# A change to a kernel

A Trainium2 kernel in Tile for eight cores. Each change is traced through the code before it is run; then its result is given, and at the end why.

## The inputs

From the reference program:

~~~python
kernel_name = 'mk_perceiver_d1_seqx_r4_82156e'
~~~

The reference program's inputs, by name, type and shape, before any split over the cores:

~~~text
x: bfloat16 [64, 32, 256]
ctx_1024: bfloat16 [64, 257, 256]
L0_xattn_Wk: bfloat16 [256, 256]
L0_xattn_Wv: bfloat16 [256, 256]
L0_xattn_bv: bfloat16 [256]
L0_xattn_Wq: bfloat16 [256, 256]
L0_xattn_bq: bfloat16 [256]
L0_xattn_Wo: bfloat16 [256, 256]
L0_xattn_bo: bfloat16 [256]
L0_attn_w_qkv: bfloat16 [256, 3072]
L0_attn_w_gate: bfloat16 [256, 1024]
L0_attn_w_out: bfloat16 [1024, 256]
L0_ffn_gate_w: bfloat16 [8, 256]
L0_ffn_w1: bfloat16 [8, 1024, 256]
L0_ffn_w2: bfloat16 [8, 256, 1024]
L0_ffn_w3: bfloat16 [8, 1024, 256]
~~~

## The kernel

This version passes the check below.

~~~python
import numpy as np
import ml_dtypes
from concourse import mybir
from concourse.libnrt import PhysicalAddress
from concourse.replica_groups import get_dma_mask_from_physical, logical_to_physical_core_id
BF = mybir.dt.bfloat16
F32 = mybir.dt.float32
U32 = mybir.dt.uint32
ACT = mybir.ActivationFunctionType
OP = mybir.AluOpType
AX = mybir.AxisListType
GROUPS = [list(range(8))]
ALL = ("core_a", "core_b", "hbm")
EPS = 1e-5
CAP = 128
def input_shard_spec():
    return {
        "x": (ALL, None, None),
        "ctx_1024": (ALL, None, None),
        "L0_ffn_w1": (ALL, None, None),
        "L0_ffn_w2": (ALL, None, None),
        "L0_ffn_w3": (ALL, None, None),
    }
def _constants():
    p = np.arange(128)
    eye = (p[:, None] == p[None, :])
    batch_of = (p[:, None] // 32 == np.arange(4)[None, :])
    causal = (p[:, None] // 32 == p[None, :] // 32) & (p[:, None] <= p[None, :])
    before = p[:, None] < p[None, :]
    slots = np.broadcast_to(np.arange(1, 2 * CAP + 1)[None, :], (128, 2 * CAP))
    experts = np.broadcast_to(np.arange(8)[None, :], (128, 8))
    early = np.concatenate([eye, batch_of], axis=1)
    late = np.concatenate([causal, before, np.ones((128, 128)), slots, experts], axis=1)
    return early.astype(ml_dtypes.bfloat16), late.astype(ml_dtypes.bfloat16)
def kernel(tc, ins, outs):
    nc = tc.nc
    pe, dve, act, pool = nc.tensor, nc.vector, nc.scalar, nc.gpsimd
    out = outs[0]
    early_np, late_np = _constants()
    early_d = nc.inline_tensor(early_np, name="early_consts")
    late_d = nc.inline_tensor(late_np, name="late_consts")
    with tc.sbuf_pool(name="sb", bufs=1) as sb, \
            tc.sbuf_pool(name="wk", bufs=2) as wk, \
            tc.psum_pool(name="ps", bufs=6) as ps, \
            tc.psum_pool(name="pt", bufs=2) as pt, \
            tc.manual_schedule(engines={mybir.EngineType.PE, mybir.EngineType.Activation, mybir.EngineType.DVE}):
        def bank(name):
            return ps.tile([128, 512], F32, name=name, tag="mm")
        def tbank(name):
            return pt.tile([128, 1024], BF, name=name, tag="tp")
        early = sb.tile([128, 132], BF, name="early")
        late = sb.tile([128, 3 * 128 + 2 * CAP + 8], BF, name="late")
        xin = sb.tile([128, 2, 256], BF, name="xin")
        wq = sb.tile([128, 2, 256], BF, name="wq")
        wk_ = sb.tile([128, 2, 256], BF, name="wkx")
        wv = sb.tile([128, 2, 256], BF, name="wv")
        wo = sb.tile([128, 2, 256], BF, name="wo")
        rows = sb.tile([1, 3, 256], BF, name="rows")
        ctx = [sb.tile([128, 4, 2, 256], BF, name=f"ctx{t}") for t in range(2)]
        cl = [sb.tile([4, 256], BF, name=f"cl{t}") for t in range(2)]
        gw = sb.tile([8, 256], BF, name="gw")
        wqkv = [sb.tile([128, 2, 1024], BF, name=f"wqkv{c}") for c in range(3)]
        wgate = sb.tile([128, 2, 1024], BF, name="wgate")
        wout = sb.tile([128, 8, 256], BF, name="wout")
        w1 = sb.tile([128, 8, 256], BF, name="w1")
        w3 = sb.tile([128, 8, 256], BF, name="w3")
        w2 = sb.tile([128, 2, 1024], BF, name="w2")
        def two(ap):
            return ap.rearrange("(a p) d -> p a d", p=128)
        ld = nc.sync.dma_start
        def load_ctx(b, q):
            q(out=ctx[b // 4][:, b % 4], in_=ins["ctx_1024"][b, 0:256, :].rearrange("(k p) d -> p k d", p=128))
        sc = act.dma_start
        ld(out=xin[:], in_=two(ins["x"][:].rearrange("b t d -> (b t) d")))
        sc(out=early[:], in_=early_d[:])
        ld(out=wq[:], in_=two(ins["L0_xattn_Wq"][:]))
        sc(out=wk_[:], in_=two(ins["L0_xattn_Wk"][:]))
        load_ctx(0, ld)
        sc(out=rows[:, 0, :], in_=ins["L0_xattn_bq"][:].unsqueeze(0))
        load_ctx(1, ld)
        for t in range(2):
            sc(out=cl[t][:], in_=ins["ctx_1024"][4 * t:4 * t + 4, 256, :])
        load_ctx(2, ld)
        load_ctx(3, sc)
        ld(out=wo[:], in_=two(ins["L0_xattn_Wo"][:]))
        ld(out=wv[:], in_=two(ins["L0_xattn_Wv"][:]))
        ld(out=rows[:, 1, :], in_=ins["L0_xattn_bv"][:].unsqueeze(0))
        ld(out=rows[:, 2, :], in_=ins["L0_xattn_bo"][:].unsqueeze(0))
        for b in range(4, 8):
            load_ctx(b, ld)
        for c in range(2):
            ld(out=wqkv[c][:], in_=two(ins["L0_attn_w_qkv"][:, 1024 * c:1024 * c + 1024]))
        ld(out=late[:], in_=late_d[:])
        ld(out=wqkv[2][:], in_=two(ins["L0_attn_w_qkv"][:, 2048:3072]))
        ld(out=wgate[:], in_=two(ins["L0_attn_w_gate"][:]))
        ld(out=gw[:], in_=ins["L0_ffn_gate_w"][:])
        ld(out=wout[:], in_=two(ins["L0_attn_w_out"][:]))
        ld(out=w1[:], in_=two(ins["L0_ffn_w1"][0]))
        ld(out=w3[:], in_=two(ins["L0_ffn_w3"][0]))
        ld(out=w2[:], in_=two(ins["L0_ffn_w2"][0]))
        ident = early[:, 0:128]
        batch_of = early[:, 128:132]
        causal = late[:, 0:128]
        before = late[:, 128:256]
        ones = late[:, 256:384]
        slots = late[:, 384:384 + 2 * CAP]
        experts = late[:, 384 + 2 * CAP:]
        causal4 = causal.unsqueeze(1).to_broadcast([128, 4, 128])
        warm = sb.tile([128, 512], BF, name="warm")
        dve.memset(warm[:], 0.0)
        one_row = sb.tile([1, 128], BF, name="one_row")
        dve.memset(one_row[:], 1.0)
        neg_half = sb.tile([128, 1], F32, name="neg_half")
        dve.memset(neg_half[:], -0.5)
        vv = sb.tile([128, 2, 16, 65], BF, name="vv")
        dve.memset(vv[:, :, :, 64:65], 1.0)
        everys = [sb.tile([128, 8, 2, 128], BF, name=f"every{dh}") for dh in range(2)]
        identf = sb.tile([128, 128], F32, name="identf")
        def keep_warm(n, rhs):
            wp = bank("warm_ps")
            for i in range(n):
                pe.matmul(wp[:], warm[:, 0:128], rhs, start=True, stop=True)
        def stats(src, tag):
            mv = sb.tile([128, 2], F32, name=f"mv_{tag}")
            rs = sb.tile([128, 1], F32, name=f"rs_{tag}")
            st = sb.tile([128, 6], F32, name=f"st_{tag}")
            dve.bn_stats(st[:], src)
            dve.bn_aggr(mv[:], st[:])
            dve.tensor_scalar(rs[:], mv[:, 1:2], EPS, None, op0=OP.add)
            pool.tensor_tensor(rs[:], rs[:], neg_half[:], op=OP.pow)
            return mv, rs
        def normalize(dst, src, mv, rs):
            dve.tensor_scalar(dst, src, mv[:, 0:1], rs[:], op0=OP.subtract, op1=OP.mult)
        def transpose_tok(src, dst, tag, copy):
            tb = tbank(f"tb_{tag}")
            for h in range(2):
                pe.transpose(tb[:, h * 128:h * 128 + 128], src[:, h * 128:h * 128 + 128], ident)
            copy(dst, tb[:, 0:256].rearrange("p (h t) -> p h t", h=2))
        amat = sb.tile([128, 2, 256], BF, name="amat")
        mmat = sb.tile([128, 2, 256], BF, name="mmat")
        woT = sb.tile([128, 2, 256], BF, name="woT")
        qb = sb.tile([128, 2], F32, name="qb")
        crow = sb.tile([1, 256], BF, name="crow")
        cb = sb.tile([128, 256], BF, name="cb")
        cols = sb.tile([128, 4], BF, name="cols")
        xc = sb.tile([128, 2, 256], F32, name="xc")
        x1 = sb.tile([128, 2, 256], F32, name="x1")
        x2 = sb.tile([128, 2, 256], F32, name="x2")
        ctxT = [sb.tile([128, 2, 4, 257], BF, name=f"ctxT{t}") for t in range(2)]
        xnT = [sb.tile([128, 2, 128], BF, name=f"xnT{t}") for t in range(2)]
        qT = [sb.tile([128, 2, 128], BF, name=f"qT{t}") for t in range(2)]
        pr = [sb.tile([128, 257], BF, name=f"pr{t}") for t in range(2)]
        pl = [sb.tile([128, 4], BF, name=f"pl{t}") for t in range(2)]
        sm = [sb.tile([128, 1], F32, name=f"sm{t}") for t in range(2)]
        rc = [sb.tile([128, 1], F32, name=f"rc{t}") for t in range(2)]
        pT = [sb.tile([128, 2, 128], BF, name=f"pT{t}") for t in range(2)]
        plT = [sb.tile([4, 128], BF, name=f"plT{t}") for t in range(2)]
        oT = [sb.tile([128, 2, 128], BF, name=f"oT{t}") for t in range(2)]
        def fold_qk():
            amat_ps = bank("amat_ps")
            for dh in range(2):
                for eh in range(2):
                    pe.matmul(amat_ps[:, dh * 256:dh * 256 + 256], wq[:, eh, dh * 128:dh * 128 + 128], wk_[:, eh, :], start=(eh == 0), stop=(eh == 1))
            act.copy(amat[:], amat_ps[:].rearrange("p (a d) -> p a d", a=2))
        def bias_cols(j):
            col_ps = bank(f"col_ps{j}")
            for eh in range(2):
                pe.matmul(col_ps[:, eh:eh + 1], rows[0:1, j, eh * 128:eh * 128 + 128], one_row[0:1, 0:1], start=True, stop=True)
            act.copy(cols[:, 2 * j:2 * j + 2], col_ps[:, 0:2])
        def fold_bq():
            qb_ps = bank("qb_ps")
            for dh in range(2):
                for eh in range(2):
                    pe.matmul(qb_ps[:, dh:dh + 1], wk_[:, eh, dh * 128:dh * 128 + 128], cols[:, eh:eh + 1], start=(eh == 0), stop=(eh == 1))
            act.copy(qb[:], qb_ps[:, 0:2])
        def transpose_wo():
            tb = tbank("woT")
            for eh in range(2):
                for fh in range(2):
                    pe.transpose(tb[:, eh * 256 + fh * 128:eh * 256 + fh * 128 + 128], wo[:, fh, eh * 128:eh * 128 + 128], ident)
            act.copy(woT[:], tb[:, 0:512].rearrange("p (a d) -> p a d", a=2))
        def fold_vo():
            mmat_ps = bank("mmat_ps")
            for dh in range(2):
                for eh in range(2):
                    pe.matmul(mmat_ps[:, dh * 256:dh * 256 + 256], wv[:, eh, dh * 128:dh * 128 + 128], woT[:, eh, :], start=(eh == 0), stop=(eh == 1))
            act.copy(mmat[:], mmat_ps[:].rearrange("p (a d) -> p a d", a=2))
            crow_ps = bank("crow_ps")
            for eh in range(2):
                pe.matmul(crow_ps[0:1, 0:256], cols[:, 2 + eh:3 + eh], woT[:, eh, :], start=(eh == 0), stop=False)
            pe.matmul(crow_ps[0:1, 0:256], one_row[0:1, 0:1], rows[0:1, 2, :], start=False, stop=True)
            act.copy(crow[:], crow_ps[0:1, 0:256])
        def bias_rows():
            cb_ps = bank("cb_ps")
            pe.matmul(cb_ps[:, 0:256], one_row[0:1, :], crow[:], start=True, stop=True)
            act.copy(cb[:], cb_ps[:, 0:256])
            for t in range(2):
                pool.tensor_tensor(xc[:, t], xin[:, t], cb[:], op=OP.add)
        def queries(t):
            q_ps = bank(f"q_ps{t}")
            for oh in range(2):
                for dh in range(2):
                    pe.matmul(q_ps[:, oh * 128:oh * 128 + 128], amat[:, dh, oh * 128:oh * 128 + 128], xnT[t][:, dh, :], start=(dh == 0), stop=(dh == 1))
            for oh in range(2):
                dve.tensor_scalar(qT[t][:, oh, :], q_ps[:, oh * 128:oh * 128 + 128], qb[:, oh:oh + 1], 1.0 / 16.0, op0=OP.add, op1=OP.mult)
        def last_keys():
            tb = tbank("clT")
            for t in range(2):
                for dh in range(2):
                    pe.transpose(tb[:, (t * 2 + dh) * 4:(t * 2 + dh) * 4 + 4], cl[t][:, dh * 128:dh * 128 + 128], ident[0:4, 0:4])
            for t in range(2):
                act.copy(ctxT[t][:, :, :, 256], tb[:, t * 8:t * 8 + 8].rearrange("p (h b) -> p h b", h=2))
        def context(t, b2):
            tb = tbank(f"ctxT{t}{b2}")
            tv = tb[:].rearrange("p (h b k) -> p h b k", h=2, b=2)
            for bi in range(2):
                for kt in range(2):
                    for dh in range(2):
                        pe.transpose(tv[:, dh, bi, kt * 128:kt * 128 + 128], ctx[t][:, 2 * b2 + bi, kt, dh * 128:dh * 128 + 128], ident)
            for dh in range(2):
                eng = dve.tensor_copy if dh == 0 else act.copy
                eng(ctxT[t][:, dh, 2 * b2:2 * b2 + 2, 0:256], tv[:, dh])
        def softmax(t):
            sp = bank(f"s_ps{t}")
            for b in range(4):
                for dh in range(2):
                    pe.matmul(sp[32 * b:32 * b + 32, 0:257], qT[t][:, dh, 32 * b:32 * b + 32], ctxT[t][:, dh, b, :], start=(dh == 0), stop=(dh == 1), tile_position=(0, 32 * b))
            nm = wk.tile([128, 1], F32, name=f"nm{t}", tag=f"nm{t}")
            dve.tensor_reduce(nm[:], sp[:, 0:257], axis=AX.X, op=OP.max, negate=True)
            act.activation(pr[t][:], sp[:, 0:257], ACT.Exp, bias=nm[:], scale=1.0, accum_out=sm[t][:])
            dve.tensor_tensor(pl[t][:], batch_of, pr[t][:, 256:257].to_broadcast([128, 4]), op=OP.mult)
            dve.reciprocal(rc[t][:], sm[t][:])
        def probs(t):
            tb = tbank(f"pT{t}")
            for kt in range(2):
                pe.transpose(tb[:, kt * 128:kt * 128 + 128], pr[t][:, kt * 128:kt * 128 + 128], ident)
            pe.transpose(tb[0:4, 256:384], pl[t][:], ident)
            dve.tensor_copy(pT[t][:], tb[:, 0:256].rearrange("p (k t) -> p k t", k=2))
            act.copy(plT[t][:], tb[0:4, 256:384])
        def gather(t):
            o_ps = bank(f"o_ps{t}")
            for dh in range(2):
                pe.matmul(o_ps[:, dh * 128:dh * 128 + 128], cl[t][:, dh * 128:dh * 128 + 128], plT[t][:], start=True, stop=False, skip_group_check=True)
                for b in range(4):
                    for kt in range(2):
                        pe.matmul(o_ps[:, dh * 128 + 32 * b:dh * 128 + 32 * b + 32], ctx[t][:, b, kt, dh * 128:dh * 128 + 128], pT[t][:, kt, 32 * b:32 * b + 32], start=False, stop=(kt == 1), skip_group_check=True)
            act.copy(oT[t][:], o_ps[:, 0:256].rearrange("p (h t) -> p h t", h=2))
        def project(t):
            a_ps = bank(f"a_ps{t}")
            for dh in range(2):
                pe.matmul(a_ps[:, 0:256], oT[t][:, dh, :], mmat[:, dh, :], start=(dh == 0), stop=(dh == 1))
            dve.scalar_tensor_tensor(x1[:, t], a_ps[:, 0:256], rc[t][:], xc[:, t], op0=OP.mult, op1=OP.add)
        gg = sb.tile([128, 2, 16, 64], BF, name="gg")
        xbT = [sb.tile([128, 2, 128], BF, name=f"xbT{t}") for t in range(2)]
        qk = [sb.tile([128, 8, 2, 128], BF, name=f"qk{t}") for t in range(2)]
        og = [sb.tile([128, 16, 64], BF, name=f"og{t}") for t in range(2)]
        ogT = [sb.tile([128, 8, 128], BF, name=f"ogT{t}") for t in range(2)]
        ams = {}
        def features(t, j2):
            f_ps = bank(f"f_ps{t}{j2}")
            for ji in range(2):
                j = 2 * j2 + ji
                for s in range(2):
                    for dh in range(2):
                        pe.matmul(f_ps[:, (2 * ji + s) * 128:(2 * ji + s) * 128 + 128], wqkv[s][:, dh, j * 128:j * 128 + 128], xbT[t][:, dh, :], start=(dh == 0), stop=(dh == 1))
            ex = wk.tile([128, 512], BF, name=f"ex{t}{j2}", tag="ex", bufs=4)
            act.activation(ex[:], f_ps[:], ACT.Exp)
            dve.tensor_scalar(ex[:], ex[:], 1.0, None, op0=OP.min)
            dve.scalar_tensor_tensor(qk[t][:, 2 * j2:2 * j2 + 2].rearrange("p j s t -> p (j s t)"), f_ps[:], 1.0, ex[:], op0=OP.add, op1=OP.max)
        def values(t, c):
            v_ps = bank(f"v_ps{t}{c}")
            for dh in range(2):
                pe.matmul(v_ps[:], xbT[t][:, dh, :], wqkv[2][:, dh, 512 * c:512 * c + 512], start=(dh == 0), stop=(dh == 1))
            act.copy(vv[:, t, 8 * c:8 * c + 8, 0:64], v_ps[:].rearrange("p (h d) -> p h d", h=8))
        def gates(t, c):
            g_ps = bank(f"g_ps{t}{c}")
            for dh in range(2):
                pe.matmul(g_ps[:], xbT[t][:, dh, :], wgate[:, dh, 512 * c:512 * c + 512], start=(dh == 0), stop=(dh == 1))
            act.activation(gg[:, t, 8 * c:8 * c + 8, :], g_ps[:].rearrange("p (h d) -> p h d", h=8), ACT.Tanh, scale=0.5)
        def scores(t, g):
            ats = [bank(f"at_ps{t}{g}{q}") for q in range(2)]
            for q in range(2):
                for i in range(4):
                    j = 4 * g + i
                    pe.matmul(ats[q][:, i * 128:i * 128 + 128], qk[t][64 * q:64 * q + 64, j, 1, :], qk[t][64 * q:64 * q + 64, j, 0, :], start=True, stop=True)
                am = wk.tile([128, 4, 128], BF, name=f"am{t}{g}{q}", tag=f"am{q}", bufs=2)
                dve.tensor_tensor(am[:], ats[q][:].rearrange("p (h t) -> p h t", h=4), causal4, op=OP.mult)
                ams[t, g, q] = am
        def mix(t, g):
            ogv = og[t][:].rearrange("p (g i q) d -> p g q i d", g=2, q=2)
            ggv = gg[:, t].rearrange("p (g i q) d -> p g q i d", g=2, q=2)
            nvs = []
            for q in range(2):
                n_ps = bank(f"n_ps{t}{g}{q}")
                nv = n_ps[:, 0:260].rearrange("p (h d) -> p h d", h=4)
                for i in range(4):
                    pe.matmul(nv[:, i, :], ams[t, g, q][:, i, :], vv[:, t, 8 * g + 2 * i + q, :], start=True, stop=True)
                nvs.append(nv)
            for q in range(2):
                nv = nvs[q]
                dn = wk.tile([128, 4], F32, name=f"dn{t}{g}{q}", tag="dn")
                dve.tensor_scalar(dn[:], nv[:, :, 64], 2.0, 2e-6, op0=OP.mult, op1=OP.add)
                og1 = wk.tile([128, 4, 64], BF, name=f"og1{t}{g}{q}", tag="og1")
                dve.scalar_tensor_tensor(og1[:], ggv[:, g, q], 1.0, nv[:, :, 0:64], op0=OP.add, op1=OP.mult)
                rd = wk.tile([128, 4], F32, name=f"rd{t}{g}{q}", tag="rd")
                dve.reciprocal(rd[:], dn[:])
                pool.tensor_tensor(ogv[:, g, q], og1[:], rd[:].unsqueeze(2).to_broadcast([128, 4, 64]), op=OP.mult)
        def flip(t, half):
            ogf = og[t][:].rearrange("p h d -> p (h d)")
            tb = tbank(f"ogT{t}{half}")
            for kt in range(4):
                pe.transpose(tb[:, kt * 128:kt * 128 + 128], ogf[:, (4 * half + kt) * 128:(4 * half + kt) * 128 + 128], ident)
            act.copy(ogT[t][:, 4 * half:4 * half + 4], tb[:, 0:512].rearrange("p (k t) -> p k t", k=4))
        def output(t):
            y_ps = bank(f"y_ps{t}")
            for kt in range(8):
                pe.matmul(y_ps[:, 0:256], ogT[t][:, kt, :], wout[:, kt, :], start=(kt == 0), stop=(kt == 7))
            dve.tensor_tensor(x2[:, t], x1[:, t], y_ps[:, 0:256], op=OP.add)
        gcT = sb.tile([128, 2, 8], F32, name="gcT")
        def router_weights():
            gsum = sb.tile([8, 1], F32, name="gsum")
            dve.tensor_reduce(gsum[:], gw[:], axis=AX.X, op=OP.add)
            dve.tensor_scalar(gsum[:], gsum[:], 1.0 / 256.0, None, op0=OP.mult)
            gcen = sb.tile([8, 256], F32, name="gcen")
            dve.tensor_scalar(gcen[:], gw[:], gsum[:], None, op0=OP.subtract)
            g_ps = bank("gcT_ps")
            for dh in range(2):
                pe.transpose(g_ps[:, dh * 8:dh * 8 + 8], gcen[:, dh * 128:dh * 128 + 128], identf[0:8, 0:8])
            act.copy(gcT[:], g_ps[:, 0:16].rearrange("p (h e) -> p h e", h=2))
        m8 = sb.tile([128, 2, 8], F32, name="m8")
        i8 = sb.tile([128, 2, 8], U32, name="i8")
        oh = sb.tile([128, 2, 2, 8], F32, name="oh")
        mask = sb.tile([128, 2, 8], BF, name="mask")
        posm = sb.tile([128, 2, 8], F32, name="posm")
        xh = sb.tile([128, 2, 256], BF, name="xh")
        pick = sb.tile([128, 2, 8, CAP], BF, name="pick")
        cstats = {}
        def router_scores(t):
            xt_ps = bank(f"xt_ps{t}")
            for h in range(2):
                pe.transpose(xt_ps[:, h * 128:h * 128 + 128], x2[:, t, h * 128:h * 128 + 128], identf[:])
            rT = wk.tile([128, 2, 128], F32, name=f"rT{t}", tag="rT")
            act.copy(rT[:], xt_ps[:, 0:256].rearrange("p (k t) -> p k t", k=2))
            cstats[t] = stats(x2[:, t], f"c{t}")
            sc_ps = bank(f"sc_ps{t}")
            for h in range(2):
                pe.matmul(sc_ps[:, 0:8], rT[:, h, :], gcT[:, h, :], start=(h == 0), stop=(h == 1))
            dve.max(m8[:, t], sc_ps[:, 0:8])
            dve.max_index(i8[:, t], m8[:, t], sc_ps[:, 0:8])
        def router_slots(t):
            fi = wk.tile([128, 2], F32, name=f"fi{t}", tag="fi")
            dve.tensor_copy(fi[:], i8[:, t, 0:2])
            dve.tensor_tensor(oh[:, t], experts.unsqueeze(1).to_broadcast([128, 2, 8]), fi[:].unsqueeze(2).to_broadcast([128, 2, 8]), op=OP.is_equal)
            dve.tensor_tensor(mask[:, t], oh[:, t, 0], oh[:, t, 1], op=OP.add)
            pos_ps = bank(f"pos_ps{t}")
            if t == 1:
                pe.matmul(pos_ps[:, 0:8], ones, mask[:, 0], start=True, stop=False)
            pe.matmul(pos_ps[:, 0:8], before, mask[:, t], start=(t == 0), stop=True)
            normalize(xh[:, t], x2[:, t], *cstats[t])
            dve.scalar_tensor_tensor(posm[:, t], pos_ps[:, 0:8], 1.0, mask[:, t], op0=OP.add, op1=OP.mult)
        def picks(t, h):
            dve.tensor_tensor(pick[:, t, :, 64 * h:64 * h + 64], slots[:, 64 * h:64 * h + 64].unsqueeze(1).to_broadcast([128, 8, 64]), posm[:, t].unsqueeze(2).to_broadcast([128, 8, 64]), op=OP.is_equal)
        w1T = sb.tile([128, 2, 8, 128], BF, name="w1T")
        w3T = sb.tile([128, 2, 8, 128], BF, name="w3T")
        w2T = sb.tile([128, 8, 256], BF, name="w2T")
        def up_weights(k, dh):
            src, dst = ((w1, w1T), (w3, w3T))[k]
            tb = tbank("wT")
            for ht in range(8):
                pe.transpose(tb[:, ht * 128:ht * 128 + 128], src[:, ht, dh * 128:dh * 128 + 128], ident)
            act.copy(dst[:, dh], tb[:].rearrange("p (a b) -> p a b", a=8))
        def down_weights(dh):
            tb = tbank("w2T")
            for ht in range(8):
                pe.transpose(tb[:, ht * 128:ht * 128 + 128], w2[:, dh, ht * 128:ht * 128 + 128], ident)
            act.copy(w2T[:, :, dh * 128:dh * 128 + 128], tb[:].rearrange("p (a b) -> p a b", a=8))
        keep_warm(8, warm[:])
        ln = {}
        for t in range(2):
            ln[t] = stats(xin[:, t], f"a{t}")
        fold_qk()
        dve.tensor_copy(identf[:], ident)
        for t in range(2):
            xn = sb.tile([128, 256], BF, name=f"xn{t}")
            normalize(xn[:], xin[:, t], *ln[t])
            transpose_tok(xn, xnT[t][:], f"xn{t}", dve.tensor_copy)
        bias_cols(0)
        fold_bq()
        context(0, 0)
        queries(0)
        last_keys()
        context(0, 1)
        softmax(0)
        queries(1)
        transpose_wo()
        bias_cols(1)
        context(1, 0)
        probs(0)
        fold_vo()
        context(1, 1)
        gather(0)
        softmax(1)
        bias_rows()
        project(0)
        probs(1)
        def ln_apply(t):
            xb = sb.tile([128, 256], BF, name=f"xb{t}")
            normalize(xb[:], x1[:, t], *ln[t])
            transpose_tok(xb, xbT[t][:], f"xb{t}", dve.tensor_copy)
        ln[0] = stats(x1[:, 0], "b0")
        gather(1)
        project(1)
        ln_apply(0)
        ln[1] = stats(x1[:, 1], "b1")
        features(0, 0)
        features(0, 1)
        ln_apply(1)
        values(0, 0)
        features(0, 2)
        features(0, 3)
        scores(0, 0)
        features(1, 0)
        gates(0, 0)
        features(1, 1)
        values(1, 0)
        mix(0, 0)
        values(0, 1)
        scores(0, 1)
        features(1, 2)
        gates(0, 1)
        features(1, 3)
        scores(1, 0)
        flip(0, 0)
        mix(0, 1)
        gates(1, 0)
        values(1, 1)
        mix(1, 0)
        scores(1, 1)
        flip(0, 1)
        gates(1, 1)
        output(0)
        mix(1, 1)
        router_weights()
        router_scores(0)
        flip(1, 0)
        up_weights(0, 0)
        flip(1, 1)
        router_slots(0)
        output(1)
        picks(0, 0)
        up_weights(0, 1)
        router_scores(1)
        up_weights(1, 0)
        picks(0, 1)
        router_slots(1)
        up_weights(1, 1)
        picks(1, 0)
        recvs = []
        for h in range(2):
            send = sb.tile([128, 8, 2, 64], BF, name=f"send{h}")
            recv = sb.tile([128, 8, 2, 64], BF, name=f"recv{h}")
            for dh in range(2):
                d_ps = bank(f"d_ps{h}{dh}")
                for t in range(2):
                    pe.matmul(d_ps[:], xh[:, t, dh * 128:dh * 128 + 128], pick[:, t, :, 64 * h:64 * h + 64], start=(t == 0), stop=(t == 1))
                eng = dve.tensor_copy if dh == 0 else act.copy
                eng(send[:, :, dh, :], d_ps[:].rearrange("p (e c) -> p e c", e=8))
            sendf = send[:].rearrange("p e h c -> p e (h c)")
            recvf = recv[:].rearrange("p e h c -> p e (h c)")
            with tc.collective(replica_groups=GROUPS, shared_outs=[recvf], sems=1, stream=f"disp{h}") as cc:
                inc = cc.remote_dma_broadcast_einops(recvf, sendf, remote_sem=cc.sems[0], rearrange="R p S f -> S p R f")
                cc.wait_inc(cc.sems[0], inc, acquire=[recvf])
            recvs.append(recv)
            if h == 0:
                picks(1, 1)
        down_weights(0)
        down_weights(1)
        keep_warm(6, pick[:, 1, 0:4, :])
        wt = sb.tile([128, 2, 4], F32, name="wt")
        comb = sb.tile([128, 2, 8], F32, name="comb")
        dve.tensor_tensor(wt[:, :, 0], m8[:, :, 1], m8[:, :, 0], op=OP.subtract)
        for t in range(2):
            dve.tensor_tensor(wt[:, t, 0:1], wt[:, t, 0:1], cstats[t][1][:], op=OP.mult)
        act.activation(wt[:, :, 1], wt[:, :, 0], ACT.Exp)
        dve.tensor_scalar(wt[:, :, 0], wt[:, :, 1], 1.0, None, op0=OP.add)
        dve.reciprocal(wt[:, :, 2], wt[:, :, 0])
        dve.tensor_tensor(wt[:, :, 3], wt[:, :, 2], wt[:, :, 1], op=OP.mult)
        dve.tensor_tensor(oh[:], oh[:], wt[:, :, 2:4].unsqueeze(3).to_broadcast([128, 2, 2, 8]), op=OP.mult)
        dve.tensor_tensor(comb[:], oh[:, :, 0], oh[:, :, 1], op=OP.add)
        silu_ready = sb.tile([128, 1], F32, name="silu_ready")
        act.activation(silu_ready[:], wt[:, 0, 2:3], ACT.Silu)
        pwT = sb.tile([CAP, 8, 2, 128], BF, name="pwT")
        def scatter_weights(t):
            tb = tbank(f"pwT{t}")
            pw = wk.tile([128, 8, CAP], BF, name=f"pw{t}", tag="pw")
            for g in range(2):
                dve.tensor_tensor(pw[:, 4 * g:4 * g + 4], pick[:, t, 4 * g:4 * g + 4], comb[:, t, 4 * g:4 * g + 4].unsqueeze(2).to_broadcast([128, 4, CAP]), op=OP.mult)
            for e in range(8):
                pe.transpose(tb[:, e * 128:e * 128 + 128], pw[:, e], ident)
            act.copy(pwT[:, :, t, :], tb[:].rearrange("p (e t) -> p e t", e=8))
        for dh in range(2):
            dve.memset(everys[dh][:], 0.0)
        hT = sb.tile([128, 8, 8, CAP], BF, name="hT")
        for half in range(2):
            for ht in range(8):
                h1 = bank(f"h1{half}{ht}")
                h3 = bank(f"h3{half}{ht}")
                for wT, hp in ((w1T, h1), (w3T, h3)):
                    for dh in range(2):
                        pe.matmul(hp[:], wT[:, dh, ht, :], recvs[half][:, :, dh, :], start=(dh == 0), stop=(dh == 1))
                sl = wk.tile([128, 512], BF, name=f"sl{half}{ht}", tag="sl", bufs=3)
                act.activation(sl[:], h1[:], ACT.Silu)
                dve.tensor_tensor(hT[:, ht, :, 64 * half:64 * half + 64], sl[:].rearrange("p (r c) -> p r c", r=8), h3[:].rearrange("p (r c) -> p r c", r=8), op=OP.mult)
                if half == 1 and ht in (1, 4):
                    scatter_weights(ht // 3)
        yrecvs = []
        ysends = []
        for dh in range(2):
            ysend = sb.tile([CAP, 8, 128], BF, name=f"ysend{dh}")
            yrecv = sb.tile([CAP, 8, 128], BF, name=f"yrecv{dh}")
            yrecvs.append(yrecv)
            for r4 in range(2):
                yp = bank(f"yp{dh}{r4}")
                for r in range(4 * r4, 4 * r4 + 4):
                    for ht in range(8):
                        pe.matmul(yp[:, (r % 4) * 128:(r % 4) * 128 + 128], hT[:, ht, r, :], w2T[:, ht, dh * 128:dh * 128 + 128], start=(ht == 0), stop=(ht == 7))
                for j in range(2):
                    eng = dve.tensor_copy if j == 0 else act.copy
                    eng(ysend[:, 4 * r4 + 2 * j:4 * r4 + 2 * j + 2], yp[:, j * 256:j * 256 + 256].rearrange("p (r d) -> p r d", r=2))
            with tc.collective(replica_groups=GROUPS, shared_outs=[yrecv[:]], sems=1, stream=f"back{dh}") as cc:
                inc = cc.remote_dma_broadcast_einops(yrecv[:], ysend[:], remote_sem=cc.sems[0], rearrange="R p S f -> S p R f")
                cc.wait_inc(cc.sems[0], inc, acquire=[yrecv[:]])
        ov = out[:].rearrange("b q d -> (b q) d").rearrange("(r t p) d -> p r t d", r=8, t=2)
        for dh in range(2):
            if dh == 1:
                keep_warm(6, ysend[:, 4:8, :])
            res = sb.tile([128, 2, 128], BF, name=f"res{dh}")
            every = everys[dh]
            for t in range(2):
                r_ps = bank(f"r_ps{t}{dh}")
                for e in range(8):
                    pe.matmul(r_ps[:, 0:128], pwT[:, e, t, :], yrecvs[dh][:, e, :], start=(e == 0), stop=(e == 7))
                dve.tensor_tensor(res[:, t, :], x2[:, t, dh * 128:dh * 128 + 128], r_ps[:, 0:128], op=OP.add)
            nc.scalar.dma_start(out=ov[:, 0, :, dh * 128:dh * 128 + 128], in_=res[:])
            with tc.collective(replica_groups=GROUPS, shared_outs=[every[:]], sems=1, stream=f"rows{dh}") as cc:
                for arm in tc.SwitchCoreId([mybir.EngineType.Pool], n=512):
                    rank = arm.logical % 8
                    root = arm.logical - rank
                    arrivals = 0
                    for r in range(1, 8):
                        src = logical_to_physical_core_id(root + r, arm.node_id_4)
                        dst = logical_to_physical_core_id(root, arm.node_id_4)
                        engines = get_dma_mask_from_physical(src, dst)
                        arrivals += bin(engines).count("1")
                        if r == rank:
                            pa = PhysicalAddress.from_phys(dst)
                            cc.remote_dma(every[:, rank], res[:], remote_sem=cc.sems[0], pid=pa.pnc, routing_id=pa.rid, dma_engine_mask=engines)
                    if rank == 0:
                        cc.wait_entry_barrier(synchronizes=[every[:]])
                        cc.wait_inc(cc.sems[0], arrivals, acquire=[every[:]])
            for t in range(2):
                nc.sync.dma_start(out=ov[:, 1:8, t, dh * 128:dh * 128 + 128], in_=every[:, 1:8, t, :])
~~~

## The check

Each version is built for the chip and then run in the instruction-level simulator with its race detector on. The run must end, and the outputs must be finite and agree with the reference within bounds. A version can fail by a data race, a semaphore race, a deadlock, NaN or inf, wrong values, a read of memory that it has not written, or a refusal by the build. The simulator fills memory that was never written with NaN and refuses most reads of bytes that still belong to an earlier tile. Tile gives a tile its slot at its first write; tiles of one tag take their slots in the order in which the code first writes them, while other ready work may be reordered; a deadlock over slots is found when the kernel is built. The race detector takes semaphore waits and drains, with what follows from them, as order. Queue order serves between TensorE's matmuls and transposes, except in the row-tile case below; on another engine it does not order a compute instruction's write after an earlier compute instruction's read, whatever the distance. It also counts as data races, when nothing orders them, two engines on one PSUM bank and 32-partition quadrant, reads included; two matmuls from different row tiles of one tiling mode into one bank and quadrant; and two Pool instructions in which different Q7 cores both read or both write the same 16 partitions, the cores being counted from each operand's start partition. A wait on an engine's compute instruction covers its earlier compute instructions. Most reads of SBUF or PSUM bytes last written under another tensor's name are refused, padding included.

## Change 1, to the kernel above

~~~diff
--- before.py
+++ after.py
@@ -41,8 +41,8 @@
     late_d = nc.inline_tensor(late_np, name="late_consts")
     with tc.sbuf_pool(name="sb", bufs=1) as sb, \
             tc.sbuf_pool(name="wk", bufs=2) as wk, \
-            tc.psum_pool(name="ps", bufs=6) as ps, \
-            tc.psum_pool(name="pt", bufs=2) as pt, \
+            tc.psum_pool(name="ps", bufs=5) as ps, \
+            tc.psum_pool(name="pt", bufs=3) as pt, \
             tc.manual_schedule(engines={mybir.EngineType.PE, mybir.EngineType.Activation, mybir.EngineType.DVE}):
         def bank(name):
             return ps.tile([128, 512], F32, name=name, tag="mm")
@@ -73,27 +73,27 @@
         sc = act.dma_start
         ld(out=xin[:], in_=two(ins["x"][:].rearrange("b t d -> (b t) d")))
         sc(out=early[:], in_=early_d[:])
+        load_ctx(0, ld)
+        load_ctx(1, sc)
         ld(out=wq[:], in_=two(ins["L0_xattn_Wq"][:]))
         sc(out=wk_[:], in_=two(ins["L0_xattn_Wk"][:]))
-        load_ctx(0, ld)
-        sc(out=rows[:, 0, :], in_=ins["L0_xattn_bq"][:].unsqueeze(0))
-        load_ctx(1, ld)
+        ld(out=rows[:, 0, :], in_=ins["L0_xattn_bq"][:].unsqueeze(0))
+        load_ctx(2, ld)
+        load_ctx(3, ld)
         for t in range(2):
-            sc(out=cl[t][:], in_=ins["ctx_1024"][4 * t:4 * t + 4, 256, :])
-        load_ctx(2, ld)
-        load_ctx(3, sc)
-        ld(out=wo[:], in_=two(ins["L0_xattn_Wo"][:]))
-        ld(out=wv[:], in_=two(ins["L0_xattn_Wv"][:]))
-        ld(out=rows[:, 1, :], in_=ins["L0_xattn_bv"][:].unsqueeze(0))
-        ld(out=rows[:, 2, :], in_=ins["L0_xattn_bo"][:].unsqueeze(0))
+            ld(out=cl[t][:], in_=ins["ctx_1024"][4 * t:4 * t + 4, 256, :])
         for b in range(4, 8):
             load_ctx(b, ld)
+        ld(out=wo[:], in_=two(ins["L0_xattn_Wo"][:]))
+        ld(out=rows[:, 1, :], in_=ins["L0_xattn_bv"][:].unsqueeze(0))
+        ld(out=wv[:], in_=two(ins["L0_xattn_Wv"][:]))
+        ld(out=rows[:, 2, :], in_=ins["L0_xattn_bo"][:].unsqueeze(0))
+        ld(out=gw[:], in_=ins["L0_ffn_gate_w"][:])
         for c in range(2):
             ld(out=wqkv[c][:], in_=two(ins["L0_attn_w_qkv"][:, 1024 * c:1024 * c + 1024]))
-        ld(out=late[:], in_=late_d[:])
         ld(out=wqkv[2][:], in_=two(ins["L0_attn_w_qkv"][:, 2048:3072]))
         ld(out=wgate[:], in_=two(ins["L0_attn_w_gate"][:]))
-        ld(out=gw[:], in_=ins["L0_ffn_gate_w"][:])
+        ld(out=late[:], in_=late_d[:])
         ld(out=wout[:], in_=two(ins["L0_attn_w_out"][:]))
         ld(out=w1[:], in_=two(ins["L0_ffn_w1"][0]))
         ld(out=w3[:], in_=two(ins["L0_ffn_w3"][0]))
@@ -185,6 +185,7 @@
                 for eh in range(2):
                     pe.matmul(mmat_ps[:, dh * 256:dh * 256 + 256], wv[:, eh, dh * 128:dh * 128 + 128], woT[:, eh, :], start=(eh == 0), stop=(eh == 1))
             act.copy(mmat[:], mmat_ps[:].rearrange("p (a d) -> p a d", a=2))
+        def fold_bias():
             crow_ps = bank("crow_ps")
             for eh in range(2):
                 pe.matmul(crow_ps[0:1, 0:256], cols[:, 2 + eh:3 + eh], woT[:, eh, :], start=(eh == 0), stop=False)
@@ -228,6 +229,7 @@
             nm = wk.tile([128, 1], F32, name=f"nm{t}", tag=f"nm{t}")
             dve.tensor_reduce(nm[:], sp[:, 0:257], axis=AX.X, op=OP.max, negate=True)
             act.activation(pr[t][:], sp[:, 0:257], ACT.Exp, bias=nm[:], scale=1.0, accum_out=sm[t][:])
+        def last_probs(t):
             dve.tensor_tensor(pl[t][:], batch_of, pr[t][:, 256:257].to_broadcast([128, 4]), op=OP.mult)
             dve.reciprocal(rc[t][:], sm[t][:])
         def probs(t):
@@ -256,6 +258,7 @@
         og = [sb.tile([128, 16, 64], BF, name=f"og{t}") for t in range(2)]
         ogT = [sb.tile([128, 8, 128], BF, name=f"ogT{t}") for t in range(2)]
         ams = {}
+        exs = {}
         def features(t, j2):
             f_ps = bank(f"f_ps{t}{j2}")
             for ji in range(2):
@@ -265,6 +268,9 @@
                         pe.matmul(f_ps[:, (2 * ji + s) * 128:(2 * ji + s) * 128 + 128], wqkv[s][:, dh, j * 128:j * 128 + 128], xbT[t][:, dh, :], start=(dh == 0), stop=(dh == 1))
             ex = wk.tile([128, 512], BF, name=f"ex{t}{j2}", tag="ex", bufs=4)
             act.activation(ex[:], f_ps[:], ACT.Exp)
+            exs[t, j2] = ex, f_ps
+        def elu(t, j2):
+            ex, f_ps = exs[t, j2]
             dve.tensor_scalar(ex[:], ex[:], 1.0, None, op0=OP.min)
             dve.scalar_tensor_tensor(qk[t][:, 2 * j2:2 * j2 + 2].rearrange("p j s t -> p (j s t)"), f_ps[:], 1.0, ex[:], op0=OP.add, op1=OP.max)
         def values(t, c):
@@ -311,11 +317,14 @@
             for kt in range(4):
                 pe.transpose(tb[:, kt * 128:kt * 128 + 128], ogf[:, (4 * half + kt) * 128:(4 * half + kt) * 128 + 128], ident)
             act.copy(ogT[t][:, 4 * half:4 * half + 4], tb[:, 0:512].rearrange("p (k t) -> p k t", k=4))
-        def output(t):
-            y_ps = bank(f"y_ps{t}")
-            for kt in range(8):
-                pe.matmul(y_ps[:, 0:256], ogT[t][:, kt, :], wout[:, kt, :], start=(kt == 0), stop=(kt == 7))
-            dve.tensor_tensor(x2[:, t], x1[:, t], y_ps[:, 0:256], op=OP.add)
+        y_ps = {}
+        def output(t, half):
+            if half == 0:
+                y_ps[t] = bank(f"y_ps{t}")
+            for kt in range(4 * half, 4 * half + 4):
+                pe.matmul(y_ps[t][:, 0:256], ogT[t][:, kt, :], wout[:, kt, :], start=(kt == 0), stop=(kt == 7))
+        def residual(t):
+            dve.tensor_tensor(x2[:, t], x1[:, t], y_ps[t][:, 0:256], op=OP.add)
         gcT = sb.tile([128, 2, 8], F32, name="gcT")
         def router_weights():
             gsum = sb.tile([8, 1], F32, name="gsum")
@@ -348,9 +357,7 @@
             dve.max(m8[:, t], sc_ps[:, 0:8])
             dve.max_index(i8[:, t], m8[:, t], sc_ps[:, 0:8])
         def router_slots(t):
-            fi = wk.tile([128, 2], F32, name=f"fi{t}", tag="fi")
-            dve.tensor_copy(fi[:], i8[:, t, 0:2])
-            dve.tensor_tensor(oh[:, t], experts.unsqueeze(1).to_broadcast([128, 2, 8]), fi[:].unsqueeze(2).to_broadcast([128, 2, 8]), op=OP.is_equal)
+            dve.tensor_tensor(oh[:, t], experts.unsqueeze(1).to_broadcast([128, 2, 8]), i8[:, t, 0:2].unsqueeze(2).to_broadcast([128, 2, 8]), op=OP.is_equal)
             dve.tensor_tensor(mask[:, t], oh[:, t, 0], oh[:, t, 1], op=OP.add)
             pos_ps = bank(f"pos_ps{t}")
             if t == 1:
@@ -374,86 +381,105 @@
             for ht in range(8):
                 pe.transpose(tb[:, ht * 128:ht * 128 + 128], w2[:, dh, ht * 128:ht * 128 + 128], ident)
             act.copy(w2T[:, :, dh * 128:dh * 128 + 128], tb[:].rearrange("p (a b) -> p a b", a=8))
-        keep_warm(8, warm[:])
+        start_exp = sb.tile([128, 1], BF, name="start_exp")
+        act.activation(start_exp[:], warm[:, 0:1], ACT.Exp)
+        keep_warm(7, warm[:])
         ln = {}
         for t in range(2):
             ln[t] = stats(xin[:, t], f"a{t}")
-        fold_qk()
-        dve.tensor_copy(identf[:], ident)
-        for t in range(2):
+        def ln_in(t):
             xn = sb.tile([128, 256], BF, name=f"xn{t}")
             normalize(xn[:], xin[:, t], *ln[t])
             transpose_tok(xn, xnT[t][:], f"xn{t}", dve.tensor_copy)
+        xb = [sb.tile([128, 256], BF, name=f"xb{t}") for t in range(2)]
+        def ln_mid(t):
+            transpose_tok(xb[t], xbT[t][:], f"xb{t}", dve.tensor_copy)
+        ln_in(0)
+        context(0, 0)
+        fold_qk()
+        ln_in(1)
         bias_cols(0)
         fold_bq()
-        context(0, 0)
+        dve.tensor_copy(identf[:], ident)
         queries(0)
+        context(0, 1)
         last_keys()
-        context(0, 1)
         softmax(0)
         queries(1)
+        context(1, 0)
+        last_probs(0)
         transpose_wo()
+        context(1, 1)
+        probs(0)
+        softmax(1)
         bias_cols(1)
-        context(1, 0)
-        probs(0)
         fold_vo()
-        context(1, 1)
+        fold_bias()
         gather(0)
-        softmax(1)
+        last_probs(1)
+        probs(1)
         bias_rows()
         project(0)
-        probs(1)
-        def ln_apply(t):
-            xb = sb.tile([128, 256], BF, name=f"xb{t}")
-            normalize(xb[:], x1[:, t], *ln[t])
-            transpose_tok(xb, xbT[t][:], f"xb{t}", dve.tensor_copy)
         ln[0] = stats(x1[:, 0], "b0")
         gather(1)
+        normalize(xb[0][:], x1[:, 0], *ln[0])
         project(1)
-        ln_apply(0)
+        ln_mid(0)
         ln[1] = stats(x1[:, 1], "b1")
         features(0, 0)
         features(0, 1)
-        ln_apply(1)
+        elu(0, 0)
+        normalize(xb[1][:], x1[:, 1], *ln[1])
         values(0, 0)
+        ln_mid(1)
+        elu(0, 1)
         features(0, 2)
         features(0, 3)
         scores(0, 0)
         features(1, 0)
+        elu(0, 2)
+        elu(0, 3)
         gates(0, 0)
         features(1, 1)
+        elu(1, 0)
+        mix(0, 0)
+        elu(1, 1)
         values(1, 0)
-        mix(0, 0)
+        scores(0, 1)
         values(0, 1)
-        scores(0, 1)
         features(1, 2)
+        scores(1, 0)
         gates(0, 1)
         features(1, 3)
-        scores(1, 0)
+        elu(1, 2)
         flip(0, 0)
         mix(0, 1)
+        elu(1, 3)
         gates(1, 0)
+        output(0, 0)
+        mix(1, 0)
+        router_weights()
         values(1, 1)
-        mix(1, 0)
         scores(1, 1)
+        gates(1, 1)
         flip(0, 1)
-        gates(1, 1)
-        output(0)
+        output(0, 1)
+        up_weights(0, 0)
+        flip(1, 0)
         mix(1, 1)
-        router_weights()
+        residual(0)
+        output(1, 0)
         router_scores(0)
-        flip(1, 0)
-        up_weights(0, 0)
+        up_weights(0, 1)
         flip(1, 1)
         router_slots(0)
-        output(1)
+        output(1, 1)
+        residual(1)
         picks(0, 0)
-        up_weights(0, 1)
+        up_weights(1, 0)
         router_scores(1)
-        up_weights(1, 0)
-        picks(0, 1)
+        up_weights(1, 1)
         router_slots(1)
-        up_weights(1, 1)
         picks(1, 0)
         recvs = []
         for h in range(2):
@@ -472,31 +498,31 @@
                 cc.wait_inc(cc.sems[0], inc, acquire=[recvf])
             recvs.append(recv)
             if h == 0:
+                picks(0, 1)
                 picks(1, 1)
-        down_weights(0)
-        down_weights(1)
-        keep_warm(6, pick[:, 1, 0:4, :])
         wt = sb.tile([128, 2, 4], F32, name="wt")
         comb = sb.tile([128, 2, 8], F32, name="comb")
         dve.tensor_tensor(wt[:, :, 0], m8[:, :, 1], m8[:, :, 0], op=OP.subtract)
         for t in range(2):
             dve.tensor_tensor(wt[:, t, 0:1], wt[:, t, 0:1], cstats[t][1][:], op=OP.mult)
         act.activation(wt[:, :, 1], wt[:, :, 0], ACT.Exp)
+        down_weights(0)
+        silu_ready = sb.tile([128, 1], F32, name="silu_ready")
+        act.activation(silu_ready[:], wt[:, 0, 1:2], ACT.Silu)
         dve.tensor_scalar(wt[:, :, 0], wt[:, :, 1], 1.0, None, op0=OP.add)
         dve.reciprocal(wt[:, :, 2], wt[:, :, 0])
         dve.tensor_tensor(wt[:, :, 3], wt[:, :, 2], wt[:, :, 1], op=OP.mult)
         dve.tensor_tensor(oh[:], oh[:], wt[:, :, 2:4].unsqueeze(3).to_broadcast([128, 2, 2, 8]), op=OP.mult)
         dve.tensor_tensor(comb[:], oh[:, :, 0], oh[:, :, 1], op=OP.add)
-        silu_ready = sb.tile([128, 1], F32, name="silu_ready")
-        act.activation(silu_ready[:], wt[:, 0, 2:3], ACT.Silu)
+        keep_warm(4, pick[:, 1, 0:4, :])
         pwT = sb.tile([CAP, 8, 2, 128], BF, name="pwT")
+        pw = sb.tile([128, 2, 8, CAP], BF, name="pw")
+        def weigh(t, g):
+            dve.tensor_tensor(pw[:, t, 4 * g:4 * g + 4], pick[:, t, 4 * g:4 * g + 4], comb[:, t, 4 * g:4 * g + 4].unsqueeze(2).to_broadcast([128, 4, CAP]), op=OP.mult)
         def scatter_weights(t):
             tb = tbank(f"pwT{t}")
-            pw = wk.tile([128, 8, CAP], BF, name=f"pw{t}", tag="pw")
-            for g in range(2):
-                dve.tensor_tensor(pw[:, 4 * g:4 * g + 4], pick[:, t, 4 * g:4 * g + 4], comb[:, t, 4 * g:4 * g + 4].unsqueeze(2).to_broadcast([128, 4, CAP]), op=OP.mult)
             for e in range(8):
-                pe.transpose(tb[:, e * 128:e * 128 + 128], pw[:, e], ident)
+                pe.transpose(tb[:, e * 128:e * 128 + 128], pw[:, t, e], ident)
             act.copy(pwT[:, :, t, :], tb[:].rearrange("p (e t) -> p e t", e=8))
         for dh in range(2):
             dve.memset(everys[dh][:], 0.0)
@@ -511,8 +537,14 @@
                 sl = wk.tile([128, 512], BF, name=f"sl{half}{ht}", tag="sl", bufs=3)
                 act.activation(sl[:], h1[:], ACT.Silu)
                 dve.tensor_tensor(hT[:, ht, :, 64 * half:64 * half + 64], sl[:].rearrange("p (r c) -> p r c", r=8), h3[:].rearrange("p (r c) -> p r c", r=8), op=OP.mult)
-                if half == 1 and ht in (1, 4):
-                    scatter_weights(ht // 3)
+                if half == 0 and ht in (2, 3, 4, 5):
+                    weigh((ht - 2) // 2, ht % 2)
+                if half == 0 and ht == 4:
+                    down_weights(1)
+                if half == 0 and ht == 7:
+                    scatter_weights(0)
+                if half == 1 and ht == 0:
+                    scatter_weights(1)
         yrecvs = []
         ysends = []
         for dh in range(2):
~~~

### Trace

1. The hunks in order.
- Pools: `ps` goes from 6 to 5 slots, `pt` from 2 to 3.
- Loads are reordered. `rows[:, 0]`, `cl` and `load_ctx(3)` move to the sync queue, and `load_ctx(1)` moves to the ACT queue.
- `fold_vo` is split, giving `fold_bias`. `softmax` is split, giving `last_probs`. `features` is split, giving `elu`, which holds `f_ps` and `ex` longer.
- `output` is split into two halves plus `residual`, with `y_ps[t]` held between them.
- `fi` is removed, so `is_equal` reads `i8` (U32) directly.
- The call sequence is reordered, with new `start_exp`, `ln_in`, `ln_mid` and `xb` tiles allocated ahead.
- `picks(0, 1)` moves behind the first dispatch. `silu_ready` reads `wt[:, 0, 1:2]`. `keep_warm` drops from 6 to 4.
- `pw` moves to `sb`, filled by `weigh`. `scatter_weights` and `down_weights(1)` move into the first FFN half.

2. Space. A `bank` is 512 × 4 = 2048 bytes and a `tbank` is 1024 × 2 = 2048 bytes. 5 + 3 = 8 banks, which is exactly PSUM. In SBUF, `pw` takes 2·8·128·2 = 4096 bytes, where two `wk` slots of 2048 stood before. `start_exp` is one column and `fi` goes away.

3. Loads. Does any consumer lose its producer? `early`, `xin`, both weights, all eight context batches 0 to 7, `cl`, three `rows`, `wo`, `wv`, `gw`, `late` and the rest each still have one DMA. Only the order and the queues change, and Tile derives the semaphores from the tile accesses. Every source is written.

4. Early sequence, producer before consumer.
- `ln_in(0)` precedes `queries(0)`, while `fold_qk`, `bias_cols(0)` and `fold_bq` supply `amat` and `qb`.
- `last_keys` writes column 256 of both `ctxT` tiles before `softmax(0)`.
- `last_probs(0)` writes `pl[0]` before `probs(0)`, and `last_probs(1)` precedes `probs(1)`.
- `fold_vo` and `fold_bias` follow `transpose_wo` and `bias_cols(1)`, and `crow` precedes `bias_rows`.
- `project(0)` has `oT[0]`, `mmat`, `rc[0]` and `xc`.
- `identf` is copied well before `router_weights`.
- `start_exp` reads `warm`, whose memset is traced earlier.
This part is complete.

5. Early slots. PE order of `tp` is xn0, ctx00, xn1, ctx01, clT, ctx10, woT, ctx11, pT0. The fourth tile needs xn0's DVE copy, which waits only on the xn0 transposes. The DVE stream xnT0, ctx00, xnT1, `identf`, `queries(0)`, ctx01 follows PE order, and so does ACT. No copy waits on a later transpose.

6. Middle slots, first stretch. Can delayed `elu` starve the five `mm` slots? PE writes f00, f01, v00, f02, f03, at000, at001, f10. Before f10 the held ones are f02 and f03 (until `elu`), at000 and at001. That is four, and the fifth is free once `elu(0, 0)`, `elu(0, 1)` and the v00 copy have run. Next comes g00. The DVE stream holds the two `am` products and then `elu(0, 2)`, all fed by matmuls already issued. `scores(0, 0)` needs `qk[0]` j 0..3, from the two earlier `elu` calls.

7. Next stretch: f11, n000, n001, v10, at010, at011, v01, f12, at100, at101, g01, f13. `elu(1, 0)` and `elu(1, 1)` precede `scores(1, 0)`. f12 lasts through g01, and at f13 the set f12, at100, at101, g01, f13 is five. DVE then runs `elu(1, 2)`, the `mix(0, 1)` reads and `elu(1, 3)`, and n010 and n011 can take the slots of at100 and at101. For `ex` with four slots, exp(1, 0) needs `elu(0, 0)`, and exp(1, 3) needs `elu(0, 3)`. Both are earlier on DVE. For `am{q}` with two slots, the third `am` needs the PE work of `mix(0, 0)` and the fourth that of `mix(0, 1)`. Both are earlier on PE.

8. The long holder is y0, written by `output(0, 0)` and released by `residual(0)` after `mix(1, 1)`. Between these come n100, n101, gcT, v11, at110, at111, g11, n110, n111. With y0 held, four slots remain. at110 can take n100's slot, read by the `mix(1, 0)` DVE work already ahead. At g11 the set y0, v11, at110, at111 leaves one slot. n110 and n111 wait on `am` products ahead of them. A strict rotation would make the fifth tile after y0 (at110) wait for `residual(0)`, which stands behind at110's own product. Tile, however, allocates from a free pool, so a released slot serves. y0 is then no cycle.

9. y1 lives over xt0, sc0 and pos0, four in all. `residual(1)` then releases it before xt1. `output(1, 0)` needs `flip(1, 0)`, fed by `mix(1, 0)`. `output(0, 1)` needs `flip(0, 1)`, fed by `mix(0, 1)`. `output(1, 1)` needs `flip(1, 1)`, after `mix(1, 1)`.

10. Does the split accumulation in `output` lose its sum? The flags are start at kt 0 and stop at kt 7. The PSUM page of the Trainium skill states that `first_mm` clears bits only in its own 2 KiB bank. Every group between sits in another bank, since y0 is still live. The sum survives.

11. Same-bank pairs. ACT reads `f_ps` in exp and DVE reads it in `scalar_tensor_tensor`, which also needs `ex` after exp and `min`, so a dependency orders them. `softmax` keeps its order through `nm`.

12. `is_equal` on BF and U32. The VectorE page of the Trainium skill says integer operands are converted to FP32, exact below 2^24. Indices 0..7 compare exactly, the same values that `fi` held. Both inputs are in SBUF, starting at partition 0.

13. Picks and weights. Dispatch 0 reads columns 0..63, from `picks(0, 0)` and `picks(1, 0)`. Dispatch 1 reads 64..127, written by `picks(0, 1)` and `picks(1, 1)` after the first trip. `keep_warm` and `weigh` follow both. At half 0, ht 2, 3, 4, 5 give `weigh` (0,0), (0,1), (1,0), (1,1). `scatter_weights(0)` comes at ht 7 and `scatter_weights(1)` at half 1, ht 0. `down_weights(1)` at ht 4 precedes every `yp`. `wt[:, 0, 1:2]` is written by exp before Silu reads it and is not overwritten.

14. FFN trips use two `mm` banks each, and the added `tp` tiles are freed by ACT copies whose transposes precede them. The collectives keep their lines, streams and semaphores.

15. The weighing. No producer is missing and no unordered pair appears. The riskiest access is y0 held across nine other banks with five slots, closed by free-pool reuse together with `residual(0)` after `mix(1, 1)`. The mixed-dtype compare is a smaller risk. The forecast is a pass, with a build-time slot deadlock as the main alternative.

Verdict before the run: it passes the check (chance of passing: 83 in 100).

### Result

The version passed the check.

## Why change 1 passed

A near version read memory that it had not written, or went out of bounds:

~~~text
concourse.bass_interp.WorkerFailure: Worker process crashed during simulation: 1 (exit code 1), 2 (exit code 1), 3 (exit code 1), 4 (exit code 1), 5 (exit code 1), 6 (exit code 1), 7 (exit code 1), 8 (exit code 1)
Worker 1 raised RuntimeError: Attempt to read data for sbuf tensor pick_215 (id: 80) accessed memory that's uninitialized
(The other workers' errors are in this exception's `raised`, and on stderr.)
~~~

From that version to this one:

~~~diff
--- before.py
+++ after.py
@@ -499,4 +499,5 @@
             recvs.append(recv)
             if h == 0:
+                picks(0, 1)
                 picks(1, 1)
         wt = sb.tile([128, 2, 4], F32, name="wt")
~~~

The easiest break is the moved half of `pick`. The change deletes `picks(0, 1)` from before the dispatch loop, so columns 64 to 127 of `pick[:, 0]` have one remaining writer: the added `picks(0, 1)` under `if h == 0:`, beside `picks(1, 1)`.

On trip h = 0 the matmuls read `pick[:, t, :, 0:64]`, written by `picks(0, 0)` and `picks(1, 0)`. The two calls then fill the upper half for both t before trip h = 1 reads `pick[:, t, :, 64:128]`. Tile orders those reads behind the writes.

The near version differs from this one only by lacking that `picks(0, 1)`. Its message names `pick_215` as uninitialized. The first read of the missing columns is likely the h = 1 matmul with t = 0; the message does not name the instruction. `weigh(0, g)` would have read the same columns later.

The rule comes from the check as stated and from the message: most reads of bytes never written are refused, and a dependency tracker cannot order a read behind a write that the code does not contain.

The other risk, slots, also held: `y_ps[t]` spans several later banks under five `mm` slots, and the build found no cycle.

The trace in hindsight. The forecast was right. Step 13 decided it: it names both writers of columns 64..127 and places them after the first trip, though step 15 ranks the slots as riskier.

Step 15's "y0 held across nine other banks" counts correctly if a bank there means a `bank()` tile: between `output(0, 0)` and `residual(0)` the code takes n100, n101, gcT, v11, at110, at111, g11, n110 and n111. These nine tiles share the four slots that `y_ps[0]` leaves.

Step 1 is false at "`scatter_weights` and `down_weights(1)` move into the first FFN half": `scatter_weights(1)` runs in the second half, at half 1, ht 0, as step 13 says. The slip does not touch the verdict.

Step 8's "Tile, however, allocates from a free pool" is consistent with the result, and the build's success settles the slot doubt. Step 12's mixed-dtype compare is settled for build and simulator only; a chip was not run.

To carry over. When a change moves a call that fills one part of a tile, list every part later read and find a remaining writer that comes before each read, on each loop trip.
